# A change to a kernel

A Trainium2 kernel in raw Bass. Each change is traced through the code before it is run; then its result is given, and at the end why.

## The inputs

From the reference program:

~~~python
kernel_name = 'mk_vit_tower_d1_tok_img1024_r4_0c5a11'
~~~

The reference program's inputs, by name, type and shape:

~~~text
x: float32 [16, 3, 96, 96]
L0_tok_weight: float32 [256, 768]
L0_tok_class_token: float32 [1, 1, 256]
L0_tok_pos_embedding: float32 [1, 1, 256]
L0_attn_Wqkv: float32 [256, 768]
L0_attn_Wout: float32 [256, 256]
L0_attn_bout: float32 [256]
L0_ffn_w_q: float32 [256, 512]
L0_ffn_w_k: float32 [256, 512]
L0_ffn_w_gate: float32 [256, 64]
L0_ffn_value_experts: float32 [8, 8, 256, 64]
L0_ffn_output_experts: float32 [8, 8, 64, 256]
~~~

## The kernel

This version passes the check below. Parts that the changes do not touch are left out, as marked.

~~~python
from contextlib import ExitStack
import numpy as np
import concourse.bass as bass
from concourse import mybir
from concourse.alu_op_type import AluOpType as ALU
ACT = mybir.ActivationFunctionType
AX = mybir.AxisListType.X
F32 = mybir.dt.float32
F32R = mybir.dt.float32r
BF16 = mybir.dt.bfloat16
U8 = mybir.dt.uint8
P = 128
B, CH, IMG, PATCH = 16, 3, 96, 16
SIDE = IMG // PATCH
NPATCH = SIDE * SIDE
S = NPATCH + 1
D = 256
KC = D // P
DIN = PATCH * PATCH * CH
DC = DIN // P
T = B * S
GI = 3
G = -(-B // GI)
R = GI * S
RL = -(-R // 16) * 16
TP = G * R
NT = -(-T // P)
HALF = T // 2
NH1, DH1 = 16, 16
PAIRS = NH1 // 2
JP = 4
RT = 2
JS = JP // RT
BI = 4
NB = B // BI
# ... lines 36 to 41 stand in the diff
NMU = C2 * NE // MEU
NMR = 4
TI = [range(t * P // S, (min((t + 1) * P, T) - 1) // S + 1) for t in range(NT)]
TI_MAX = max(len(i) for i in TI)
TROWS = [min(P, T - t * P) for t in range(NT)]
ROUND = 12582912.0
Q_EPS = 1e-5
BIG = 3.0e38
# ... lines 50 to 55 left out
NCONST = _w
def shape_constants():
    c = np.zeros((P, NCONST), np.float32)
    def put(name, a):
        c[:a.shape[0], _C[name][0]:_C[name][0] + a.shape[1]] = a
    r = np.arange(P)
    put("ident", np.eye(P, dtype=np.float32))
    i = ((r % DH1) // 2).astype(np.float32)
    theta = np.power(np.float32(10000.0), np.float32(-2.0) * (i - np.float32(1.0)) / np.float32(DH1))
    ang = (np.arange(S, dtype=np.float32)[None, :] * theta[:, None].astype(np.float32)).astype(np.float32)
    put("cos", np.cos(ang))
    put("sin", np.sin(ang) * np.where(r % 2 == 0, -1.0, 1.0)[:, None].astype(np.float32))
# ... lines 68 to 77 stand in the diff
    rows = np.zeros((3, 2 * R), np.float32)
    rows[0, :R] = 1.0
    rows[1, :R] = np.arange(R) % S == 0
    rows[2, R:] = 1.0
    put("rowsel", rows)
    put("hsel", (np.arange(NH2 * NE)[:, None] // NE == np.arange(NH2)[None, :]).astype(np.float32))
    return c
def bcast(ap, axis, n):
    v = ap.unsqueeze(axis)
    shape = list(v.shape)
    shape[axis] = n
    return v.to_broadcast(shape)
def vit_block(nc, x, tokw, vecs, consts, wqkv, wout, w2, ve, oe, mask_rows, out):
    with ExitStack() as ctx:
        def sem(name):
            return ctx.enter_context(nc.semaphore(name))
        def sbuf(stack, name, shape, dt=F32, side="left"):
            return stack.enter_context(nc.sbuf_tensor(name, shape, dt, side=side))
        cst = sbuf(ctx, "cst", [P, NCONST])
# ... lines 97 to 113 left out
        xhat = sbuf(ctx, "xhat", [R, 2, D])
        first = ExitStack()
        proj = ExitStack()
        wqhi = sbuf(proj, "wqhi", [P, 5, KC, D], F32R, "right")
# ... lines 118 to 125 stand in the diff
        xp = sbuf(tok, "xp", [RL, G, DIN])
        sqjunk = sbuf(tok, "sqjunk", [R, 2, DIN])
        NQB = 3
        qb = sbuf(tok, "qb", [R, NQB, DIN], BF16)
        NQT = 4
        qT = sbuf(tok, "qT", [P, NQT, DC, R + 1], BF16)
        tw = sbuf(tok, "tw", [P, DC * D])
        tern = sbuf(tok, "tern", [P, DC * D], BF16)
        vrow = sbuf(tok, "vrow", [3, D])
        wqraw = sbuf(tok, "wqraw", [P, 5, KC, D])
# ... lines 136 to 141 left out
        iam = sbuf(tok, "iam", [R, G])
        qsc = sbuf(tok, "qsc", [R, G])
        dqs = sbuf(tok, "dqs", [R, G])
        tok.close()
# ... lines 146 to 160 stand in the diff
        first.close()
        last = ctx
        v2 = sbuf(last, "v2", [P, NT, NH2, DH2])
        x2hi = sbuf(ctx, "x2hi", [P, KC, TP], F32R)
        x2lo = sbuf(ctx, "x2lo", [P, KC, TP], F32R)
        h1T = sbuf(last, "h1T", [P, KC, TP])
        ez = sbuf(last, "ez", [P, NT, NH2 * NE])
        gate = sbuf(last, "gate", [P, NT, NH2, NE])
        gtop = sbuf(last, "gtop", [P, NT, NH2])
        geq = sbuf(last, "geq", [P, 2, NH2, NE])
        grk = sbuf(last, "grk", [P, 2, NH2])
        onehot = sbuf(last, "onehot", [P, NT, NH2, NE], U8)
        gm = sbuf(last, "gm", [P, NT, NH2, NE])
        gmThi = sbuf(last, "gmThi", [NH2 * NE, T], F32R)
# ... lines 175 to 190 stand in the diff
        def oe_units(name, n, dt):
            return [sbuf(last, f"{name}{u}", [P, OEU, D], dt) for u in n]
        late = range(NOE, NOR)
        oeraw, oehi, oelo = oe_units("oeraw", [1], F32), oe_units("oehi", late, F32R), oe_units("oelo", late, F32R)
        maskb = sbuf(last, "maskb", [P, NMR, MEU, T], BF16)
# ... lines 196 to 204 left out
        ps = ctx.enter_context(nc.psum_tensor("ps", [P, 8, 512], F32))
# ... lines 206 to 208 left out
        ve_in = [sem(f"ve_in{e}") for e in range(NVR)]
        oe_in = [sem(f"oe_in{e}") for e in range(NOR)]
        mask_out = sem("mask_out")
        mask_in = [sem(f"mask_in{w}") for w in range(NMR)]
# ... lines 213 to 222 stand in the diff
            a, b = _C[name]
            return cst[0:rows, a:b]
        def images(g):
            return min(GI, B - g * GI)
        def split3(pe, o, lhi, llo, rhi, rlo, start, stop):
# ... lines 228 to 240 stand in the diff
            return len([j for j in PJ[:n + 1] if j[0] == "v" or j[3] % 2 == 0])
        def rope_reads(n):
            return QSTEPS * len([j for j in PJ[:n - PJ[n][3] % 2] if j[0] == "qk" and j[3] % 2 == 0]) + 2
        QK2 = [(hf, c, kind) for hf in range(2) for c in range(C2) for kind in "kq"]
# ... lines 245 to 276 left out
        def _(sp):
# ... lines 278 to 280 left out
            sp.dma_start(cst[:, 0:P], consts[:, 0:P]).then_inc(ident_in, 16)
# ... lines 282 to 285 left out
            sp.dma_start(cst[:, P:], consts[:, P:]).then_inc(const_in, 16)
# ... lines 287 to 289 left out
            sp.dma_start(wqraw[:], wqkv).then_inc(wqkv_in, 16)
# ... lines 291 to 294 left out
            def ve_load(e):
                sp.wait_ge(sm["vehi_ready"], e - NVR + 1)
                sp.wait_ge(sm["velo_ready"], e - NVR + 1)
# ... lines 298 to 304 left out
            def mask_load(w):
                if w >= NMR:
                    sp.wait_ge(sm["glo_ready"], MEU * (w - NMR + 1))
                c, e = w * MEU // NE, w * MEU % NE
                for p_ in range(2):
                    r0 = (2 * c + p_) * NE + e
                    sp.dma_start(maskb[p_ * DH2:(p_ + 1) * DH2, w % NMR],
                                 bcast(mask_rows[r0:r0 + MEU], 0, DH2)).then_inc(mask_in[w % NMR], 16)
# ... lines 313 to 322 left out
            sp.wait_ge(sm["s2_ps"], G)
# ... lines 324 to 335 left out
                    sp.wait_ge(sm["out_ready"], 2 * m + hf + 1)
                    sp.dma_start(out[m, :, hf], yo[:, m, hf]).then_inc(out_done, 16)
            sp.wait_ge(out_done, 16 * 2 * KC)
        @block.gpsimd
        def _(pool):
            pool.memset(ones[:], 1.0).then_inc(sm["pool_setup"], 1)
            pool.memset(half_neg[:], -0.5).then_inc(sm["pool_setup"], 1)
            pool.wait_ge(sm["pool_setup"], 2)
            def qkv_lo(b):
                pool.wait_ge(sm["wqhi_ready"], b + 1)
                pool.tensor_tensor(wqlo[:, b], wqraw[:, b], wqhi[:, b].bitcast(F32),
                                   ALU.subtract).then_inc(sm["wqlo_ready"], 1)
            for g in range(G):
                pool.wait_ge(sm["sq_done"], g + 1)
                s_ = slice(g, g + 1)
                pool.tensor_scalar(msq[:, s_], ssq[:, s_], 1.0 / DIN, 1e-6, ALU.mult, ALU.add).then_inc(sm["msq_ready"], 1)
# ... lines 352 to 354 left out
            pool.tensor_copy(gate_sel[:], bcast(cols("hsel", NH2 * NE), 2, DH2)).then_inc(sm["pool_setup"], 1)
            def w2_lo(n):
                pool.wait_ge(sm["w2hi_ready"], n + 1)
                part = slice(n % 2 * W2C // 2, (n % 2 + 1) * W2C // 2)
                pool.tensor_tensor(w2lo[:, n // 2, part], w2raw[:, n // 2, part], w2hi[:, n // 2, part].bitcast(F32),
                                   ALU.subtract).then_inc(sm["w2lo_ready"], 1)
# ... lines 361 to 365 left out
            rstd_of(0, 1)
            for g in range(G - 1):
                pool.wait_ge(sm["xhat_ready"], g + 1 if g + 2 < G else G)
# ... lines 369 to 374 stand in the diff
            for n in range(4):
                pool.wait_ge(sm["den_ps"], max(n - 1, 0) + 1)
                w2_lo(n)
            def ve_lo(e):
                if e >= NVR:
                    pool.wait_ge(sm["ve_ps"], NT * (e - NVR + 1))
                pool.wait_ge(sm["vehi_ready"], e + 1)
                pool.tensor_tensor(velo[:, e % NVR], veraw[:, e % NVR], vehi[:, e % NVR].bitcast(F32),
                                   ALU.subtract).then_inc(sm["velo_ready"], 1)
            for g in range(GI):
                rstd_of(1, g)
            pool.wait_ge(sm["x2lo_ready"], GI)
# ... lines 387 to 391 left out
            def less_max(g):
                k, n = g % 2, C2 * images(g)
                pool.wait_ge(sm["sc_ready"], g + 1)
                pool.tensor_tensor(sc[:, k, 0:n], sc[:, k, 0:n], bcast(mx2[:, k, 0:n], 2, S),
                                   ALU.subtract).then_inc(sm["sub_ready"], 1)
            def probabilities(g):
                k, ni = g % 2, images(g)
                n = C2 * ni
                pool.wait_ge(sm["rs_ready"], g + 1)
                pool.tensor_tensor(prob[:, :, g * R:g * R + ni * S].rearrange("p c (i s) -> p c i s", s=S),
                                   pe2[:, k, 0:n].rearrange("p (c i) s -> p c i s", c=C2),
                                   bcast(rs2[:, k, 0:n].rearrange("p (c i) -> p c i", c=C2), 3, S),
                                   ALU.mult).then_inc(sm["p2_ready"], 1)
# ... lines 405 to 408 left out
            for n in range(NJ):
# ... lines 410 to 417 left out
                if n >= LAST:
                    e, t, h0, h1 = JOBS[n]
                    m, hs = TROWS[t], slice(h0, h1)
                    pool.wait_ge(sm["sel_ready"], n - NT + 1)
                    pool.tensor_tensor(v2[0:m, t, hs], v2[0:m, t, hs], bcast(gtop[0:m, t, hs], 2, DH2),
                                       ALU.mult).then_inc(sm["v2_ready"], 1)
        @block.scalar
        def _(act):
# ... lines 426 to 431 left out
            def round_up(g):
                act.wait_ge(sm["qpar"], g + 1)
                act.activation(xp[0:R, g], xp[0:R, g], ACT.Copy, bias=ROUND,
                               scale=qsc[:, g:g + 1]).then_inc(sm["yround_ready"], 1)
            def quantised_T(g):
# ... lines 437 to 439 left out
                src = ps[:, g % 2, :].bitcast(BF16)[:, 0:DC * (R + 1)].rearrange("p (c t) -> p c t", c=DC)
                act.activation(qT[:, g % NQT, :, 0:R], src[:, :, 0:R], ACT.Copy).then_inc(sm["qT2_sb"], 1)
            def x1_hi(g):
                act.wait_ge(sm["x1T_ps"], g + 1)
                act.activation(x1hi[:, :, g * R:(g + 1) * R],
                               ps[:, 4 + g % 2, 0:KC * R].rearrange("p (c t) -> p c t", c=KC),
                               ACT.Copy).then_inc(sm["x1hi_ready"], 1)
            def wq_hi(b):
                act.wait_ge(wqkv_in, 16)
                act.activation(wqhi[:, b], wqraw[:, b], ACT.Copy).then_inc(sm["wqhi_ready"], 1)
            def w2_hi(n):
                part = slice(n % 2 * W2C // 2, (n % 2 + 1) * W2C // 2)
                act.wait_ge(w2_in, 16)
                act.activation(w2hi[:, n // 2, part], w2raw[:, n // 2, part], ACT.Copy).then_inc(sm["w2hi_ready"], 1)
            def proj_read(n):
                what, a, c, kind = PJ[n]
                if what == "qk" and kind % 2:
                    return
                act.wait_ge(sm["proj1_ps"], n + 1)
                if what == "qk":
# ... lines 460 to 478 stand in the diff
                act.activation(biasb[:], ps[0:R, 7, :].rearrange("p (a d) -> p a d", a=2),
                               ACT.Copy).then_inc(sm["bias_sb"], 1)
            square(0)
# ... lines 482 to 490 left out
            act.activation(tern[:], tw[:], ACT.Copy, bias=-ROUND).then_inc(sm["tern_ready"], 1)
# ... lines 492 to 505 left out
            wq_hi(3)
            x1_hi(1)
            wq_hi(4)
# ... lines 509 to 520 stand in the diff
                if kind == 1 and b >= 1:
# ... lines 522 to 528 stand in the diff
                        src = src.rearrange("p r (c x) -> p r c x", c=KC)
                        dst = ed[:, :, :, 2 * t:2 * t + 2].rearrange("p r c i j s -> p r c (i j s)")
                    act.activation(dst, src, ACT.Exp, scale=DH1 ** -0.5).then_inc(sm["exp_ready"], 1)
# ... lines 532 to 540 stand in the diff
                    act.wait_ge(sm["ve_ps"], NT * (e - NVR + 1))
                act.activation(vehi[:, e % NVR], veraw[:, e % NVR], ACT.Copy).then_inc(sm["vehi_ready"], 1)
            for b in range(NB):
                exps(b, 0)
# ... lines 545 to 547 left out
            def x2_hi(g):
                act.wait_ge(sm["x2T_ps"], g + 1)
                src = ps[:, 2 + g % 2, 0:2 * KC * R].rearrange("p (a c t) -> p a c t", a=2, c=KC)
                act.activation(h1T[:, :, g * R:(g + 1) * R], src[:, 1], ACT.Copy)
                act.activation(x2hi[:, :, g * R:(g + 1) * R], src[:, 0], ACT.Copy).then_inc(sm["x2hi_ready"], 1)
            def exp_gate(t):
                act.wait_ge(sm["gate_ps"], t + 1)
                act.activation(ez[0:TROWS[t], t], ps[0:TROWS[t], t % 2, 0:NH2 * NE], ACT.Exp,
                               scale=-1.0).then_inc(sm["ez_ready"], 1)
            def qk2_evac(n):
                hf, c, kind = QK2[n]
                act.wait_ge(sm["qk2_ps"], n + 1)
                src, col = ps[:, 4 + n % 4, 0:HALF], slice(hf * HALF, (hf + 1) * HALF)
# ... lines 561 to 570 stand in the diff
                elif kind == "gate":
                    exp_gate(n)
                elif kind == "qk":
                    qk2_evac(n)
            def first_expert(g):
                act.wait_ge(sm["ve_ps"], g + 1)
                act.activation(v2[0:TROWS[g], g].rearrange("p a b -> p (a b)"), ps[0:TROWS[g], 4 + g % 4, :],
                               ACT.Copy).then_inc(sm["sel0_ready"], 1)
            def exp2(g):
                act.wait_ge(sm["sub_ready"], g + 1)
                if g >= 2:
                    act.wait_ge(sm["p2_ready"], g - 1)
                n = C2 * images(g)
                act.activation(pe2[:, g % 2, 0:n], sc[:, g % 2, 0:n], ACT.Exp).then_inc(sm["e2_ready"], 1)
            def gmT_evac(g):
                act.wait_ge(sm["gmT_ps"], g + 1)
                act.activation(gmThi[:, g * P:g * P + TROWS[g]], ps[0:NH2 * NE, g % 2, 0:TROWS[g]],
                               ACT.Copy).then_inc(sm["gmThi_ready"], 1)
# ... lines 589 to 595 stand in the diff
                ins.then_inc(sm["ptb_ready"], 1)
            def oe_hi(u):
                act.wait_ge(oe_in[u % NOR], 16 * (u // NOR + 1))
                if u >= NOR:
                    act.wait_ge(sm["main_ps"], OEU * (u - NOR + 1))
                act.activation(oehi[u % NOR][:], oeraw[RAW[u]][:], ACT.Copy).then_inc(sm["oehi_ready"], 1)
# ... lines 602 to 605 left out
            for n in range(2 * C2):
                c, hf = n // 2, n % 2
                act.wait_ge(sm["gateb_ps"], n + 1)
                act.activation(gateb[:, c, hf * HALF:(hf + 1) * HALF], ps[:, hf, 0:HALF],
                               ACT.Copy).then_inc(sm["gateb_ready"], 1)
# ... lines 611 to 619 left out
            def oT_hi(c):
                act.wait_ge(sm["ot_ready"], c)
                if c >= 2:
                    act.wait_ge(sm["glo_ready"], (c - 1) * NE)
                act.activation(oT[:, c % 2, 0], ot[:], ACT.Copy).then_inc(sm["oThi_ready"], 1)
# ... lines 625 to 629 left out
        def _(dve):
            count = {}
            def step(name, ins):
                count[name] = count.get(name, 0) + 1
                ins.then_inc(sm[name], 1)
                dve.wait_ge(sm[name], count[name])
# ... lines 636 to 639 left out
            def quant_scales(groups):
                def each(op):
                    for g in groups:
                        op(slice(g, g + 1)).then_inc(sm["qchain"], 1)
# ... lines 644 to 649 left out
                for g in groups:
                    s_ = slice(g, g + 1)
                    dve.scalar_tensor_tensor(out=qsc[:, s_], in0=rrms[:, s_], scalar=127.0, in1=iam[:, s_],
                                             op0=ALU.mult, op1=ALU.mult).then_inc(sm["qpar"], 1)
# ... lines 654 to 693 left out
            dve.tensor_reduce(small[:, 0:1], tw[:], AX, ALU.add, apply_absolute_value=True).then_inc(sm["wabs"], 1)
# ... lines 695 to 699 left out
            dve.tensor_scalar(tw[:], tw[:], -1.0, ROUND, ALU.max, ALU.add).then_inc(sm["tern_pre"], 1)
# ... lines 701 to 709 left out
            dve.tensor_scalar(dqs[:], amc[:], small[0:R, 3:4], None, ALU.mult).then_inc(sm["dqs_ready"], 1)
# ... lines 711 to 731 left out
            def rope(hf, c, kinds=(0, 2)):
                im = slice(hf * B // 2, (hf + 1) * B // 2)
                def by_image(a):
                    return a.rearrange("p (i s) -> p i s", s=S)
                def many(ins):
                    ins.then_inc(sm["rope_t"], 1)
                    count["rope_t"] = count.get("rope_t", 0) + 1
                cos, sin = bcast(cols("cos"), 1, B // 2), bcast(cols("sin"), 1, B // 2)
                for kind in kinds:
                    n, w = PJ.index(("qk", hf, c, kind)), kind // 2
                    own, other = (by_image(ps[:, PJB[m], 0:HALF]) for m in (n, n + 1))
                    tmp, part = by_image(ropet[:, w]), by_image(ropex[:, w])
                    dve.wait_ge(sm["proj1_ps"], n + 2)
                    many(dve.tensor_tensor(part, other, sin, ALU.mult))
# ... lines 746 to 759 stand in the diff
            rope(1, 0)
            rope(1, 1, (0,))
            causal(0)
            rope(1, 1, (2,))
            dve.wait_ge(sm["proj1_ps"], NPJ)
            dve.memset(yT[:, :, T:TP], 0.0).then_inc(sm["yT_pad"], 1)
            def denominators(b):
# ... lines 767 to 769 left out
                dve.reciprocal(rden[:], ps[:, 5 + 2 * (b % 2), 0:UN * S]).then_inc(sm["rden_ready"], 1)
            def normalise(b):
                dve.wait_ge(sm["rden_ready"], b + 1)
                dve.wait_ge(sm["pv_ps"], b + 1)
                dve.tensor_tensor(yT[:, :, b * BI * S:(b + 1) * BI * S],
                                  ps[:, 4 + 2 * (b % 2), 0:UN * S].rearrange("p (c t) -> p c t", c=KC),
                                  rden[:].rearrange("p (c t) -> p c t", c=KC), ALU.mult).then_inc(sm["yT_ready"], 1)
# ... lines 777 to 814 left out
            def gates(tiles):
                m, n, w = TROWS[tiles[0]], len(tiles), slice(tiles[0], tiles[-1] + 1)
                dve.wait_ge(sm["ez_ready"], tiles[-1] + 1)
                def heads(a):
                    return a.rearrange("p t h e -> p (t h) e")
                z, gt, eq, hot = ez[0:m, w], heads(gate[0:m, w]), heads(geq[0:m, 0:n]), heads(onehot[0:m, w])
                top, first = gtop[0:m, w].rearrange("p t h -> p (t h)"), grk[0:m, 0:n].rearrange("p t h -> p (t h)")
# ... lines 822 to 825 left out
                step("gchain", dve.tensor_tensor(eq, eq, bcast(cols("rank", m), 1, n * NH2), ALU.mult))
                step("gchain", dve.tensor_reduce(first, eq, AX, ALU.max))
                step("gchain", dve.tensor_tensor(hot, eq, bcast(first, 2, NE), ALU.is_equal))
                dve.tensor_tensor(heads(gm[0:m, w]), hot, gt, ALU.mult).then_inc(sm["gm_ready"], 1)
            def row_max(g):
                k, n = g % 2, C2 * images(g)
# ... lines 832 to 839 stand in the diff
                dve.wait_ge(sm["e2_ready"], g + 1)
                if g >= 2:
                    dve.wait_ge(sm["p2_ready"], g - 1)
                step("schain", dve.tensor_reduce(sm2[:, k, 0:n], pe2[:, k, 0:n], AX, ALU.add))
                dve.reciprocal(rs2[:, k, 0:n], sm2[:, k, 0:n]).then_inc(sm["rs_ready"], 1)
# ... lines 845 to 851 left out
            def select(n):
                e, t, h0, h1 = JOBS[n]
                dve.wait_ge(sm["ve_ps"], n + 1)
                if e == 1:
                    dve.wait_ge(sm["sel0_ready"], t + 1)
                else:
                    dve.wait_ge(sm["sel_ready"], n - 2 * NT + 1)
                m = TROWS[t]
                dve.copy_predicated(v2[0:m, t, h0:h1], bcast(onehot[0:m, t, h0:h1, e], 2, DH2),
                                    ps[0:m, JBANK[n], 0:(h1 - h0) * DH2].rearrange("p (a b) -> p a b", b=DH2)).then_inc(
                    sm["sel_ready"], 1)
            def first_chunk(hf):
                col = slice(hf * HALF, (hf + 1) * HALF)
                dve.wait_ge(sm["pv0_ps"], hf + 1)
                if hf == 0:
                    dve.wait_ge(sm["gateb_ready"], 2 * C2)
                step("oT_hi", dve.tensor_tensor(ot[:, col], ps[:, 2 + hf, 0:HALF], gateb[:, 0, col], ALU.mult))
                step("oT_hi", dve.tensor_copy(oT[:, 0, 0, col], ot[:, col]))
                dve.wait_ge(mask_in[0], 32)
                dve.tensor_tensor(gx[:, 0, 0, hf], maskb[:, 0, 0, col], oT[:, 0, 0, col].bitcast(F32),
                                  ALU.mult).then_inc(sm["g_ready"], 1)
# ... lines 873 to 878 stand in the diff
                gate_halves(t)
            for n in range(NT, NJ):
                select(n)
                if n >= LAST + NT and n < LAST + NT + 2:
# ... lines 883 to 895 left out
            for k in range(1, C2 * NE):
                c, w = k // NE, k // MEU
                if k % NE == PV_AT + 3 and c + 1 < C2:
                    o = PVB[c + 1]
                    dve.wait_ge(sm["pv2_ps"], c + 1)
                    dve.tensor_tensor(by_half(ot[:]), ps[:, o:o + 2, 0:HALF], by_half(gateb[:, c + 1]),
                                      ALU.mult).then_inc(sm["ot_ready"], 1)
# ... lines 903 to 914 left out
                dve.tensor_tensor(gx[:, k % NGR].rearrange("p a b t -> p a (b t)"),
                                  bcast(maskb[:, w % NMR, k % MEU], 1, 2), oT[:, c % 2].bitcast(F32),
                                  ALU.mult).then_inc(sm["glo_ready"], 1)
            for m in range(KC):
                for hf in range(2):
                    dve.wait_ge(sm["acc_done"], 2 * m + hf + 1)
                    dve.tensor_tensor(yo[:, m, hf], ps[:, 2 * m + hf, 0:HALF], h1T[:, m, hf * HALF:(hf + 1) * HALF],
                                      ALU.add).then_inc(sm["out_ready"], 1)
        @block.tensor
        def _(pe):
# ... lines 925 to 935 left out
            def qT_there(g):
                pe.wait_ge(sm["qT2_sb"], g + 1)
            def turn_q(g):
# ... lines 939 to 943 left out
                dst = ps[:, g % 2, :].bitcast(BF16)
# ... lines 945 to 958 left out
            def turn_x(g):
                pe.wait_ge(sm["xhat_ready"], g + 1)
                if g >= 2:
                    pe.wait_ge(sm["x1lo_ready"], g - 1)
# ... lines 963 to 966 left out
            WB = (0, 2, 1, 3)
            def bank_free(m):
                if PJ[m][0] == "v" or PJ[m][3] % 2 == 0:
                    pe.wait_ge(sm["act_read"], act_reads(m))
                if PJ[m][0] == "qk":
                    pe.wait_ge(sm["rope_t"], rope_reads(m))
            def proj_job(n):
                what, a, c, kind = PJ[n]
                pe.wait_ge(sm["x1lo_ready"], GI if n < NEARLY else G)
                pe.wait_ge(sm["wqlo_ready"], WB[kind] + 1 if what == "qk" else 5)
# ... lines 977 to 980 left out
                elif PJB[n] >= 4:
                    pe.wait_ge(sm["x1lo_ready"], G)
# ... lines 983 to 986 left out
                if what == "qk":
                    for k in range(KC):
                        wb, tc, col = WB[kind], slice(a * HALF, (a + 1) * HALF), slice(c * P, (c + 1) * P)
# ... lines 990 to 1000 stand in the diff
                if what == "turn":
                    turn_q(n)
                elif what == "total":
# ... lines 1004 to 1010 left out
                else:
                    proj_job(n)
            for n in range(NSTART, NPJ):
# ... lines 1014 to 1019 stand in the diff
                    for n in range(NPJ):
                        if PJB[n] < 4 and n not in PJPREV:
                            bank_free(n)
                for t in range(2):
                    if b + kind:
                        pe.wait_ge(sm["exp_ready"], 4 * b + 2 * kind + t - 1)
                    for ii in range(2):
                        i = b * BI + 2 * t + ii
                        for c in range(KC):
# ... lines 1029 to 1037 stand in the diff
                    pe.wait_ge(sm["act_read"], act_reads(NPJ - 1))
                    pe.wait_ge(sm["rope_t"], rope_reads(NPJ - 1))
                if b >= 2:
                    pe.wait_ge(sm["yT_ready"], b - 1)
                for ii in range(BI):
                    if ii % 2 == 0:
                        pe.wait_ge(sm["en_ready"], 2 * b + ii // 2 + 1)
# ... lines 1045 to 1053 left out
            def denominators(b):
                pe.wait_ge(sm["exp_ready"], 4 * b + 4)
                if b < 2:
                    pe.wait_ge(sm["act_read"], act_reads(NPJ - 1))
                    pe.wait_ge(sm["rope_t"], rope_reads(NPJ - 1))
# ... lines 1059 to 1065 stand in the diff
                if g < NOP:
                    pe.wait_ge(wout_in, 16)
                    pe.wait_ge(sm["yT_ready"], NB - 1)
                else:
# ... lines 1070 to 1076 left out
            def turn_x2(g):
# ... lines 1078 to 1082 left out
                for a in range(2):
                    for c in range(KC):
                        src = (h[:, g] if a else xhat[:, g % 2])[:, c * P:(c + 1) * P]
# ... lines 1086 to 1112 left out
            def qk2_job(n):
                hf, c, kind = QK2[n]
# ... lines 1115 to 1120 left out
                else:
                    pe.wait_ge(sm["qk2_ready"], n - 3)
# ... lines 1123 to 1129 left out
            pe.wait_ge(sm["w2lo_ready"], 4)
# ... lines 1131 to 1140 left out
            def value_job(n):
                e, t, h0, h1 = JOBS[n]
                before = JPREV[n]
                if before < 0:
                    pe.wait_ge(sm["qk2_ready"], 4 * C2 - 4 + n + 1)
                elif before < NT:
                    pe.wait_ge(sm["sel0_ready"], before + 1)
                else:
                    pe.wait_ge(sm["sel_ready"], before - NT + 1)
                if t == 0:
                    pe.wait_ge(sm["velo_ready"], e + 1)
# ... lines 1152 to 1155 left out
                ins.then_inc(sm["ve_ps"], 1)
            def turn_gates(t):
# ... lines 1158 to 1163 left out
                pe.transpose(ps[0:NH2 * NE, t % 2, 0:m], gm[0:m, t].rearrange("p a b -> p (a b)"),
                             cst[0:m, 0:m]).then_inc(sm["gmT_ps"], 1)
            def gate_rows(n):
# ... lines 1167 to 1172 left out
                rows, col = gate_sel[:, 2 * c:2 * c + 2].rearrange("p a b -> p (a b)"), slice(hf * HALF, (hf + 1) * HALF)
                pe.matmul(ps[:, hf, 0:HALF], rows, gmTlo[:, col], start=True, stop=False)
                pe.matmul(ps[:, hf, 0:HALF], rows, gmThi[:, col], start=False, stop=True).then_inc(sm["gateb_ps"], 1)
            def scores2(g):
# ... lines 1177 to 1192 stand in the diff
                if t < 2:
                    pe.wait_ge(sm["gateb_ready"], 2 * C2)
                else:
# ... lines 1196 to 1203 stand in the diff
                for i in TI[t]:
                    kind = (i // (B // 2), t > 0 and i in TI[t - 1], t + 1 < NT and i in TI[t + 1])
                    if runs and runs[-1][0] == kind:
                        runs[-1][1].append(i)
                    else:
                        runs.append((kind, [i]))
# ... lines 1210 to 1217 left out
            def pair_attention(c):
                o = PVB[c]
                if c < 3:
                    pe.wait_ge(sm["sel_ready"], max(m for m in range(NJ) if JBANK[m] in (o, o + 1)) - NT + 1)
                else:
                    pe.wait_ge(sm["ot_ready"], c - 2)
# ... lines 1224 to 1226 left out
                ins.then_inc(sm["pv2_ps"], 1)
            def product(k, m, hf):
                u = k // OEU
                col = slice(m * P, (m + 1) * P)
                return split3(pe, ps[:, 2 * m + hf, 0:HALF], oehi[u % NOR][:, k % OEU, col], oelo[u % NOR][:, k % OEU, col],
                              gx[:, k % NGR, 0, hf], gx[:, k % NGR, 1, hf], k == 0, k == C2 * NE - 1)
            def first_product(hf):
                def operands(m):
                    return ps[:, 2 * m + hf, 0:HALF], slice(m * P, (m + 1) * P)
                if hf == 0:
                    pe.wait_ge(sm["oelo_ready"], 1)
                    pe.wait_ge(sm["ptb_ready"], NT)
                pe.wait_ge(sm["g_ready"], hf + 1)
                for m in range(KC):
                    o, col = operands(m)
                    pe.matmul(o, oelo[0][:, 0, col], gx[:, 0, 0, hf], start=True, stop=False)
                    pe.matmul(o, oehi[0][:, 0, col], gx[:, 0, 0, hf], start=False, stop=False)
                pe.wait_ge(sm["glo_ready" if hf else "g0_ready"], 1)
                for m in range(KC):
                    o, col = operands(m)
# ... lines 1247 to 1249 left out
            for n in range(NJ):
# ... lines 1251 to 1260 left out
                if n in (LAST + NT, LAST + NT + 1):
                    hf = n - LAST - NT
                    for t in range(half_tile + 1) if hf == 0 else range(half_tile + 1, NT):
                        pe.wait_ge(sm["v2_ready"], t + 1)
                        pe.wait_ge(sm["ptb_ready"], t + 1)
                        if t == 0:
                            pe.wait_ge(sm["sc_ready"], G)
                        ins = attend2(0, t, 2)
                    ins.then_inc(sm["pv0_ps"], 1)
# ... lines 1270 to 1273 left out
            for k in range(1, C2 * NE):
                pe.wait_ge(sm["oelo_ready"], k // OEU + 1)
                pe.wait_ge(sm["glo_ready"], k + 1)
# ... lines 1277 to 1285 left out
def kernel(**inputs):
# ... lines 1287 to 1290 left out
    rows = np.zeros((G * GI, S, DIN), np.float32)
    rows[:B, 1:] = patches
    rows = np.concatenate([rows.reshape(G, R, DIN), np.zeros((G, RL - R, DIN), np.float32)], 1)
    tokw = np.asarray(inputs["L0_tok_weight"]).T.reshape(DC, P, D).transpose(1, 0, 2).reshape(P, DC * D)
    vecs = np.concatenate([np.asarray(inputs["L0_tok_pos_embedding"]).reshape(1, D),
                           np.asarray(inputs["L0_tok_class_token"]).reshape(1, D),
                           np.asarray(inputs["L0_attn_bout"]).reshape(1, D)])
# ... lines 1298 to 1304 stand in the diff
    ve = np.asarray(inputs["L0_ffn_value_experts"]).transpose(0, 2, 1, 3)
    ve = ve.reshape(NE, KC, P, NH2 * DH2).transpose(0, 2, 1, 3)
    oe = np.asarray(inputs["L0_ffn_output_experts"]).reshape(NE, C2, 2 * DH2, D).transpose(1, 0, 2, 3)
    oe = oe.reshape(C2, NE // OEU, OEU, P, D).transpose(0, 1, 3, 2, 4).reshape(NOU, P, OEU, D)
    arrays = {"x_rows": rows, "tok_weight": tokw, "vectors": vecs, "constants": shape_constants(),
              "w_qkv": wqkv, "w_out": wout, "w_qkgate": w2, "value_w": ve, "output_w": oe}
# ... lines 1311 to 1319 left out
~~~

## The check

Each version is built for the chip and then run in the instruction-level simulator with its race detector on. The run must end, and the outputs must be finite and agree with the reference within bounds. A version can fail by a data race, a semaphore race, a deadlock, NaN or inf, wrong values, a read of memory that it has not written, or a refusal by the build. The simulator fills memory that was never written with NaN and refuses most reads of bytes that still belong to an earlier tile. The race detector takes semaphore waits and drains, with what follows from them, as order. Queue order serves between TensorE's matmuls and transposes, except in the row-tile case below; on another engine it does not order a compute instruction's write after an earlier compute instruction's read, whatever the distance. It also counts as data races, when nothing orders them, two engines on one PSUM bank and 32-partition quadrant, reads included; two matmuls from different row tiles of one tiling mode into one bank and quadrant; and two Pool instructions in which different Q7 cores both read or both write the same 16 partitions, the cores being counted from each operand's start partition. A wait on an engine's compute instruction covers its earlier compute instructions. Most reads of SBUF or PSUM bytes last written under another tensor's name are refused, padding included.

## Change 1, to the kernel above

~~~diff
--- before.py
+++ after.py
@@ -36,6 +36,7 @@
 UN = KC * BI
 NH2, DH2, NE = 8, 64, 8
 C2 = NH2 // 2
+QR = DH2 + S
 OEU = 4
 NOU = C2 * NE // OEU
 MEU = 2
@@ -68,10 +69,11 @@
     scale2 = DH2 ** -0.5
     put("par", np.stack([(r // DH1) % 2 == 0, (r // DH1) % 2 == 1, (r < DH2) * scale2, (r >= DH2) * scale2]
                     + [r // 32 % JS == j for j in range(JS)], 1))
-    r2, k2 = np.arange(2 * S), np.arange(S)
-    put("keep", ((r2 % S)[:, None] <= k2[None, :]).astype(np.float32))
-    put("cbias", np.where(k2[None, :] > (r2 % S)[:, None], -BIG, 0.0).astype(np.float32))
-    put("blk2", ((r2 // S)[:, None] == np.arange(32)[None, :] // DH1).astype(np.float32))
+    k2 = np.arange(S)
+    key = r % DH2
+    put("keep", ((key < S)[:, None] & (key[:, None] <= k2[None, :])).astype(np.float32))
+    put("cbias", np.where((k2[None, :] > (r % DH2)[:, None]) & (r % DH2 < S)[:, None], -BIG, 0.0).astype(np.float32))
+    put("blk2", ((key < S)[:, None] & ((r // DH2)[:, None] == np.arange(32)[None, :] // DH1)).astype(np.float32))
     put("blk", np.concatenate([(t * P + r)[:, None] // S == t * P // S + np.arange(TI_MAX)[None, :]
                                for t in range(NT)], 1).astype(np.float32))
     put("rank", np.tile(np.arange(NE, 0, -1, dtype=np.float32), (P, 1)))
@@ -118,8 +120,8 @@
         wqlo = sbuf(proj, "wqlo", [P, 5, KC, D], F32R, "right")
         x1hi = sbuf(proj, "x1hi", [P, KC, TP], F32R, "right")
         x1lo = sbuf(proj, "x1lo", [P, KC, TP], F32R, "right")
-        x1hi2 = sbuf(proj, "x1hi2", [P, KC, B, 2, S], F32R, "right")
-        x1lo2 = sbuf(proj, "x1lo2", [P, KC, B, 2, S], F32R, "right")
+        x1hi2 = sbuf(proj, "x1hi2", [P, KC, B, DH2], F32R, "right")
+        x1lo2 = sbuf(proj, "x1lo2", [P, KC, B, DH2], F32R, "right")
         wo = sbuf(first, "wo", [P, KC, D])
         biasb = sbuf(first, "biasb", [R, 2, D])
         tok = ExitStack()
@@ -146,15 +148,15 @@
         ropet = sbuf(first, "ropet", [P, 2, HALF])
         ropex = sbuf(first, "ropex", [P, 2, HALF])
         qun = sbuf(first, "qun", [P, KC, B, JS, S])
-        kun = sbuf(first, "kun", [P, KC, B, 2, S])
+        kun = sbuf(first, "kun", [P, KC, B, QR])
         qrot = sbuf(first, "qrot", [P, KC, B, JS, S])
-        krot = sbuf(first, "krot", [P, KC, B, 2, S])
-        vblk = sbuf(first, "vblk", [2 * S, B, PAIRS, 2, DH1])
+        krot = sbuf(first, "krot", [P, KC, B, QR])
+        vblk = sbuf(first, "vblk", [QR, B, PAIRS, 2, DH1])
         w2raw = sbuf(first, "w2raw", [P, KC, W2C])
         proj.close()
         soft = ExitStack()
-        en = sbuf(soft, "en", [2 * S, 2, 2, RT, KC, 2, JS, S], F32, "right")
-        ed = sbuf(soft, "ed", [2 * S, RT, KC, BI, JS, S], F32, "right")
+        en = sbuf(soft, "en", [QR, 2, 2, RT, KC, 2, JS, S], F32, "right")
+        ed = sbuf(soft, "ed", [QR, RT, KC, BI, JS, S], F32, "right")
         rden = sbuf(soft, "rden", [P, UN * S], F32, "right")
         yT = sbuf(soft, "yT", [P, KC, TP], F32, "right")
         soft.close()
@@ -175,16 +177,16 @@
         gmTlo = sbuf(last, "gmTlo", [NH2 * NE, T], F32R)
         maskT = sbuf(last, "maskT", [NH2 * NE, T], BF16)
         gateb = sbuf(last, "gateb", [P, C2, T])
-        sc = sbuf(last, "sc", [2 * S, 2, C2 * GI, S])
-        pe2 = sbuf(last, "pe2", [2 * S, 2, C2 * GI, S])
-        mx2 = sbuf(last, "mx2", [2 * S, 2, C2 * GI])
-        sm2 = sbuf(last, "sm2", [2 * S, 2, C2 * GI])
-        rs2 = sbuf(last, "rs2", [2 * S, 2, C2 * GI])
-        prob = sbuf(last, "prob", [2 * S, C2, T])
+        sc = sbuf(last, "sc", [QR, 2, C2 * GI, S])
+        pe2 = sbuf(last, "pe2", [QR, 2, C2 * GI, S])
+        mx2 = sbuf(last, "mx2", [QR, 2, C2 * GI])
+        sm2 = sbuf(last, "sm2", [QR, 2, C2 * GI])
+        rs2 = sbuf(last, "rs2", [QR, 2, C2 * GI])
+        prob = sbuf(last, "prob", [QR, C2, T])
         ptb = sbuf(last, "ptb", [P, NT, NH2, TI_MAX, S])
         yo = sbuf(last, "yo", [P, KC, 2, HALF])
         qk = ExitStack()
-        q2 = sbuf(qk, "q2", [P, C2, B, 2, S])
+        q2 = sbuf(qk, "q2", [P, C2, T])
         k2 = sbuf(qk, "k2", [P, C2, T])
         qk.close()
         NOR, NOE = 4, 2
@@ -213,10 +215,10 @@
         out_done = sem("out_done")
         names = """pool_setup ident_ready bias_ps bias_sb wabs tot_ps wscale clip_t tern_pre tern_ready sq_done msq_ready rrms_ready
             qpar dqs_ready amaxed yround_ready qb_ready qT_ps proj_ps h0_ready lnv_ready rstd_ready xhat_ready x1T_ps x1hi_ready
-            x1lo_ready x1_twice wqhi_ready wqlo_ready w2hi_ready w2lo_ready act_read rope_t proj1_ps qT2_sb
+            x1lo_ready x1_apart apart_zero keys_zero vblk_zero wqhi_ready wqlo_ready w2hi_ready w2lo_ready act_read rope_t proj1_ps qT2_sb
             s_ps exp_ready en_ready pv_ps den_ps rden_ready yT_ready yT_pad op_ps h0b_ready h1_ready x2T_ps x2hi_ready
             x2lo_ready qk2_ps qk2_ready gate_ps ez_ready gchain gm_ready gmT_ps gmThi_ready gmTlo_ready maskT_ready gateb_ps gateb_ready
-            s2_ps sc_ready sub_ready e2_ready schain rs_ready p2_ready pt_ps pv0_ps g0_ready pv2_ps ot_ready glo_ready ptb_ready vehi_ready velo_ready ve_ps sel0_ready sel_ready
+            s2_ps sc_ready sub_ready e2_ready schain sc_zero rs_ready p2_ready pt_ps pv0_ps g0_ready pv2_ps ot_ready glo_ready ptb_ready vehi_ready velo_ready ve_ps sel0_ready sel_ready
             v2_ready oT_hi oThi_ready oTlo_ready g_ready main_ps oehi_ready oelo_ready acc_done out_ready qchain lnchain""".split()
         sm = {n: sem(n) for n in names}
         def cols(name, rows=P):
@@ -228,13 +230,14 @@
             pe.matmul(o, llo, rhi, start=start, stop=False)
             pe.matmul(o, lhi, rlo, start=False, stop=False)
             return pe.matmul(o, lhi, rhi, start=False, stop=stop)
-        NV = B // 2
+        NVI = 4
+        NV = B // NVI
         def qk_set(hf, c):
             return [("qk", hf, c, kind) for kind in range(4)]
         PJ = qk_set(0, 0) + qk_set(0, 1) + [("v", m, 0, 0) for m in range(NV // 2)] + qk_set(1, 0)
         PJ += [("v", m, 0, 0) for m in range(NV // 2, NV)] + qk_set(1, 1)
         NPJ, NEARLY = len(PJ), KC * 4
-        PJB = [6, 7, 0, 1] + [2, 3, 4, 5] + [6, 7, 0, 1] + [2, 3, 4, 5] + [6, 7, 0, 1] + [6, 7, 4, 5]
+        PJB = [6, 7, 0, 1] + [2, 3, 4, 5] + [6, 7] + [0, 1, 2, 3] + [4, 5] + [6, 7, 4, 5]
         PJPREV = [max([m for m in range(n) if PJB[m] == PJB[n]], default=-1) for n in range(NPJ)]
         QSTEPS = 5
         def act_reads(n):
@@ -369,6 +372,11 @@
                 qkv_lo(g)
                 if g + 2 < G:
                     rstd_of(0, g + 2)
+            for apart in (x1hi2, x1lo2):
+                pool.memset(apart[:, :, :, S:].bitcast(F32), 0.0).then_inc(sm["apart_zero"], 1)
+            pool.memset(vblk[:].rearrange("p i h a b -> p (i h a b)"), 0.0).then_inc(sm["vblk_zero"], 1)
+            for keys in (kun, krot):
+                pool.memset(keys[:, :, :, S:DH2], 0.0).then_inc(sm["keys_zero"], 1)
             pool.wait_ge(sm["x1lo_ready"], G)
             for g in range(G):
                 pool.tensor_tensor(h[:, g], h[:, g], biasb[:, 1], ALU.add).then_inc(sm["h0b_ready"], 1)
@@ -460,19 +468,18 @@
                     if n == 0:
                         act.wait_ge(sm["qb_ready"], G)
                     im = slice(a * B // 2, (a + 1) * B // 2)
-                    dst, par = (kun, 0) if kind else (qun, 4)
                     src = ps[:, PJB[n], 0:HALF].rearrange("p (i s) -> p i s", s=S)
                     for j in range(2):
-                        ins = act.activation(dst[:, c, im, j], src, ACT.Copy,
-                                             scale=cols("par")[:, par + j:par + j + 1])
+                        dst = kun[:, c, im, DH2 * j:DH2 * j + S] if kind else qun[:, c, im, j]
+                        ins = act.activation(dst, src, ACT.Copy, scale=cols("par")[:, (0 if kind else 4) + j:][:, 0:1])
                 else:
                     if a == 0:
-                        act.wait_ge(sm["wqlo_ready"], 5)
-                    src = ps[0:2 * S, PJB[n], :].rearrange("p (h a b) -> p h a b", a=2, b=DH1)
-                    dst = vblk[:, 2 * a:2 * a + 2].rearrange("p i h a b -> p (i h) a b")
-                    for p_ in range(2):
-                        ins = act.activation(dst[:, :, p_], src[:, :, p_], ACT.Copy,
-                                             scale=cols("blk2", 2 * S)[:, DH1 * p_:DH1 * p_ + 1])
+                        act.wait_ge(sm["vblk_zero"], 1)
+                    for ii in range(2):
+                        src = ps[DH2 * ii:DH2 * ii + S, PJB[n], :].rearrange("p (i a x) -> p i a x", a=2, x=P)
+                        for p_ in range(2):
+                            dst = vblk[DH2 * p_:DH2 * p_ + S, NVI * a + ii:NVI * (a + 1):2, :, p_]
+                            ins = act.activation(dst, src[:, :, p_].rearrange("p i (h d) -> p i h d", d=DH1), ACT.Copy)
                 ins.then_inc(sm["act_read"], 1)
             def bias_rows():
                 act.wait_ge(sm["bias_ps"], 1)
@@ -509,12 +516,11 @@
             for g in range(2, G):
                 x1_hi(g)
                 w2_hi(g - 2)
-            def x1_pairs(hf):
+            def x1_apart(hf):
                 tc, im = slice(hf * HALF, (hf + 1) * HALF), slice(hf * B // 2, (hf + 1) * B // 2)
-                for once, twice in ((x1hi, x1hi2), (x1lo, x1lo2)):
+                for once, apart in ((x1hi, x1hi2), (x1lo, x1lo2)):
                     src = once[:, :, tc].bitcast(F32).rearrange("p c (i s) -> p c i s", s=S)
-                    for p_ in range(2):
-                        act.activation(twice[:, :, im, p_], src, ACT.Copy).then_inc(sm["x1_twice"], 1)
+                    act.activation(apart[:, :, im, 0:S], src, ACT.Copy).then_inc(sm["x1_apart"], 1)
             def exps(b, kind):
                 if kind == 0 and b >= 2:
                     act.wait_ge(sm["pv_ps"], b - 1)
@@ -522,7 +528,7 @@
                     act.wait_ge(sm["den_ps"], b)
                 for t in range(2):
                     act.wait_ge(sm["s_ps"], 4 * b + 2 * kind + t + 1)
-                    src = ps[0:2 * S, 2 * t:2 * t + 2, 0:KC * 2 * JS * S]
+                    src = ps[0:QR, 2 * t:2 * t + 2, 0:KC * 2 * JS * S]
                     if kind == 0:
                         dst = en[:, b % 2, t].rearrange("p r c i j s -> p r (c i j s)")
                     else:
@@ -532,9 +538,9 @@
             for n in range(NPJ):
                 proj_read(n)
                 if n == 2:
-                    x1_pairs(0)
+                    x1_apart(0)
                 elif n == 6:
-                    x1_pairs(1)
+                    x1_apart(1)
             def ve_hi(e):
                 act.wait_ge(ve_in[e % NVR], 16 * (e // NVR + 1))
                 if e >= NVR:
@@ -561,10 +567,7 @@
                 if kind == "k":
                     act.activation(k2[:, c, col], src, ACT.Copy).then_inc(sm["qk2_ready"], 1)
                 else:
-                    for p_ in range(2):
-                        ins = act.activation(q2[:, c, 8 * hf:8 * hf + 8, p_], src.rearrange("p (i s) -> p i s", s=S),
-                                             ACT.Copy, scale=cols("par")[:, 2 + p_:3 + p_])
-                    ins.then_inc(sm["qk2_ready"], 1)
+                    act.activation(q2[:, c, col], src, ACT.Copy, scale=DH2 ** -0.5).then_inc(sm["qk2_ready"], 1)
             for kind, n in D_ORDER:
                 if kind == "turn":
                     x2_hi(n)
@@ -589,7 +592,7 @@
             def spread_p(t):
                 m = TROWS[t]
                 act.wait_ge(sm["pt_ps"], t + 1)
-                src = ps[0:m, t % 2, 0:NH2 * S].rearrange("p (h s) -> p h s", h=NH2)
+                src = ps[0:m, t % 2, :].rearrange("p (h s) -> p h s", h=NH2)[:, :, 0:S]
                 for j in range(len(TI[t])):
                     ins = act.activation(ptb[0:m, t, :, j], src, ACT.Copy,
                                          scale=cols("blk", m)[:, t * TI_MAX + j:t * TI_MAX + j + 1])
@@ -746,14 +749,14 @@
                     dve.wait_ge(sm["act_read"], act_reads(n))
                     step("rope_t", dve.tensor_tensor(tmp, own, cos, ALU.mult))
                     step("rope_t", dve.tensor_tensor(tmp, tmp, part, ALU.add))
-                    dst, par = (krot, 0) if kind else (qrot, 4)
                     for j in range(2):
-                        many(dve.tensor_scalar(dst[:, c, im, j], tmp, cols("par")[:, par + j:par + j + 1], None, ALU.mult))
+                        dst = krot[:, c, im, DH2 * j:DH2 * j + S] if kind else qrot[:, c, im, j]
+                        many(dve.tensor_scalar(dst, tmp, cols("par")[:, (0 if kind else 4) + j:][:, 0:1], None, ALU.mult))
             def causal(b):
                 for t in range(2):
                     dve.wait_ge(sm["exp_ready"], 4 * b + t + 1)
                     v = en[:, b % 2, t].rearrange("p r c i j s -> p (r c i j) s")
-                    dve.tensor_tensor(v, v, bcast(cols("keep", 2 * S), 1, 2 * KC * JP),
+                    dve.tensor_tensor(v, v, bcast(cols("keep", QR), 1, 2 * KC * JP),
                                       ALU.mult).then_inc(sm["en_ready"], 1)
             rope(0, 0)
             rope(0, 1)
@@ -832,8 +835,10 @@
                 dve.wait_ge(sm["s2_ps"], g + 1)
                 if g >= 2:
                     dve.wait_ge(sm["e2_ready"], g - 1)
-                src = ps[0:2 * S, 2 + g % 2, 0:n * S].rearrange("p (u s) -> p u s", s=S)
-                step("schain", dve.tensor_tensor(sc[:, k, 0:n], src, bcast(cols("cbias", 2 * S), 1, n), ALU.add))
+                for p_ in range(2):
+                    rows = slice(DH2 * p_, DH2 * p_ + S)
+                    src = ps[rows, 2 + p_, 0:n * S].rearrange("p (u s) -> p u s", s=S)
+                    step("schain", dve.tensor_tensor(sc[rows, k, 0:n], src, bcast(cols("cbias")[rows], 1, n), ALU.add))
                 dve.tensor_reduce(mx2[:, k, 0:n], sc[:, k, 0:n], AX, ALU.max).then_inc(sm["sc_ready"], 1)
             def row_sum(g):
                 k, n = g % 2, C2 * images(g)
@@ -873,6 +878,7 @@
                 step("oT_hi", dve.tensor_tensor(oT[:, 0, 1, col], ot[:, col], oT[:, 0, 0, col].bitcast(F32), ALU.subtract))
                 dve.tensor_tensor(gx[:, 0, 1, hf], maskb[:, 0, 0, col], oT[:, 0, 1, col].bitcast(F32),
                                   ALU.mult).then_inc(sm["glo_ready" if hf else "g0_ready"], 1)
+            step("sc_zero", dve.memset(sc[:].rearrange("p a u s -> p (a u s)"), 0.0))
             for tiles in GATES:
                 gates(tiles)
             for t in range(NT):
@@ -990,11 +996,13 @@
                         ins = split3(pe, ps[:, PJB[n], 0:HALF], wqhi[:, wb, k, col], wqlo[:, wb, k, col],
                                      x1hi[:, k, tc], x1lo[:, k, tc], k == 0, k == KC - 1)
                 else:
-                    pe.wait_ge(sm["x1_twice"], 4 * (2 * a * 2 // B + 1))
-                    for ii in range(2):
+                    pe.wait_ge(sm["apart_zero"], 2)
+                    pe.wait_ge(sm["x1_apart"], 2 * (a * NVI * 2 // B + 1))
+                    for ii in range(NVI // 2):
+                        i = NVI * a + 2 * ii
                         for k in range(KC):
-                            xh, xl = (x[:, k, 2 * a + ii].rearrange("p a s -> p (a s)") for x in (x1hi2, x1lo2))
-                            ins = split3(pe, ps[0:2 * S, PJB[n], ii * D:(ii + 1) * D], xh, xl,
+                            xh, xl = (x[:, k, i:i + 2].rearrange("p i s -> p (i s)")[:, 0:QR] for x in (x1hi2, x1lo2))
+                            ins = split3(pe, ps[0:QR, PJB[n], ii * D:(ii + 1) * D], xh, xl,
                                          wqhi[:, 4, k], wqlo[:, 4, k], k == 0, k == KC - 1)
                 ins.then_inc(sm["proj1_ps"], 1)
             for what, n in START:
@@ -1014,6 +1022,7 @@
                 proj_job(n)
             def scores(b, kind):
                 late = b * BI * 2 // B + 1
+                pe.wait_ge(sm["keys_zero"], 2)
                 pe.wait_ge(sm["rope_t"], 2 * QSTEPS * KC * late)
                 pe.wait_ge(sm["act_read"], act_reads(PJ.index(("qk", late - 1, KC - 1, 2))))
                 if b == kind == 0:
@@ -1029,9 +1038,9 @@
                             o = (c * 2 + ii) * JS * S
                             for r in range(RT):
                                 rows = slice(r * P // RT, (r + 1) * P // RT)
-                                key = (kun if kind else krot)[rows, c, i].rearrange("p a b -> p (a b)")
+                                key = (kun if kind else krot)[rows, c, i]
                                 qry = (qun if kind else qrot)[rows, c, i].rearrange("p a b -> p (a b)")
-                                ins = pe.matmul(ps[0:2 * S, 2 * t + r, o:o + JS * S], key, qry, start=True, stop=True)
+                                ins = pe.matmul(ps[0:QR, 2 * t + r, o:o + JS * S], key, qry, start=True, stop=True)
                     ins.then_inc(sm["s_ps"], 1)
             def attend(b):
                 if b < 2:
@@ -1059,7 +1068,7 @@
                 if b >= 2:
                     pe.wait_ge(sm["yT_ready"], b - 1)
                 for j in range(JP):
-                    ins = pe.matmul(ps[32 * j:32 * j + 32, 5 + 2 * (b % 2), 0:UN * S], cols("blk2", 2 * S),
+                    ins = pe.matmul(ps[32 * j:32 * j + 32, 5 + 2 * (b % 2), 0:UN * S], cols("blk2", QR),
                                     ed[:, j // JS, :, :, j % JS], start=True, stop=True)
                 ins.then_inc(sm["den_ps"], 1)
             def out_proj(g):
@@ -1177,16 +1186,18 @@
                 if g < 2:
                     pe.wait_ge(sm["x2lo_ready"], G)
                     pe.wait_ge(sm["qk2_ready"], 4 * C2)
-                else:
-                    pe.wait_ge(sm["sc_ready"], g - 1)
+                if g:
+                    pe.wait_ge(sm["sc_ready"], g)
                 ni = images(g)
                 for c in range(C2):
                     for ii in range(ni):
                         i = g * GI + ii
                         tc = slice(i * S, (i + 1) * S)
                         u = c * ni + ii
-                        ins = pe.matmul(ps[0:2 * S, 2 + g % 2, u * S:(u + 1) * S], q2[:, c, i].rearrange("p a b -> p (a b)"), k2[:, c, tc],
-                                        start=True, stop=True)
+                        for p_ in range(2):
+                            rows = slice(DH2 * p_, DH2 * (p_ + 1))
+                            ins = pe.matmul(ps[DH2 * p_:DH2 * p_ + S, 2 + p_, u * S:(u + 1) * S], q2[rows, c, tc], k2[rows, c, tc],
+                                            start=True, stop=True)
                 ins.then_inc(sm["s2_ps"], 1)
             def turn_p(t):
                 pe.wait_ge(sm["p2_ready"], TILE_G[t] + 1)
@@ -1196,8 +1207,8 @@
                     pe.wait_ge(sm["ptb_ready"], t - 1)
                 m = TROWS[t]
                 for c in range(C2):
-                    ins = pe.transpose(ps[0:m, t % 2, c * 2 * S:(c + 1) * 2 * S], prob[:, c, t * P:t * P + m],
-                                       cst[0:2 * S, 0:2 * S])
+                    ins = pe.transpose(ps[0:m, t % 2, c * P:c * P + QR], prob[:, c, t * P:t * P + m],
+                                       cst[0:QR, 0:QR])
                 ins.then_inc(sm["pt_ps"], 1)
             def attend2(c, t, o):
                 m, runs = TROWS[t], []
@@ -1298,7 +1309,8 @@
     w = np.asarray(inputs["L0_attn_Wqkv"])
     wq, wk, wv = w[:, :D], w[:, D:2 * D], w[:, 2 * D:]
     swap = np.arange(D) ^ 1
-    wqkv = np.stack([wq, wk, wq[:, swap], wk[:, swap], wv], 1).reshape(KC, P, 5, D).transpose(1, 2, 0, 3)
+    heads = wv.reshape(D, NH1 // 2, 2, DH1).transpose(0, 2, 1, 3).reshape(D, D)
+    wqkv = np.stack([wq, wk, wq[:, swap], wk[:, swap], heads], 1).reshape(KC, P, 5, D).transpose(1, 2, 0, 3)
     wout = np.asarray(inputs["L0_attn_Wout"]).reshape(KC, P, D).transpose(1, 0, 2)
     w2 = np.concatenate([np.asarray(inputs["L0_ffn_w_q"]), np.asarray(inputs["L0_ffn_w_k"]),
                          np.asarray(inputs["L0_ffn_w_gate"])], 1).reshape(KC, P, -1).transpose(1, 0, 2)
~~~

### Trace

1. Hunks in order (S=37, R=111, G=6, T=592, HALF=296, QR=101).
- `QR` is added; `keep`, `cbias`, `blk2` are keyed on `r % DH2`.
- `x1hi2/x1lo2` become [P,2,16,64], `kun/krot` [P,2,16,101]; `vblk`, `en`, `ed`, `sc`, `pe2`, `mx2`, `sm2`, `rs2`, `prob` get 101 partitions; `q2` becomes [P,4,T].
- Semaphores: `x1_apart` replaces `x1_twice`; `apart_zero`, `keys_zero`, `vblk_zero`, `sc_zero` are new.
- NV=4, NPJ=20, new `PJB`.
- Pool: five memsets.
- ScalarE: `proj_read` destinations, its `wqlo_ready` wait replaced, `x1_apart`, `exps`, `qk2_evac`, `spread_p`.
- VectorE: `rope`, `causal`, `row_max` on banks 2 and 3, the `sc` memset.
- TensorE: value jobs, `scores`, `denominators`, `scores2` in two row halves, `turn_p`.
- Host: `wv` columns permuted.

2. Space. Growth per partition on the left: `kun`, `krot` go from 2·16·74·4=9472 to 12928 bytes, +6912 together. On the right `x1hi2`, `x1lo2` shrink from 9472 to 8192. `q2` shrinks from 18944 to 9472. The total cannot be formed from the printed lines.

3. Do the Pool memsets overwrite live `tok` bytes? `kun`, `krot`, `vblk` are allocated after `tok.close()`, so they alias `xp`, `sqjunk`, `qb`, `qT`, `tw`, `tern`, `wqraw`. The memsets follow the loop over g=0..4, whose last trip waits `xhat_ready >= G` = 6 (g+2=6 is not below G). An `xhat` of group 5 lies downstream of its quantisation, transpose and token matmul, so the ScalarE, VectorE and TensorE users of those buffers are ordered before. `wqraw` is different: its last reader is `qkv_lo(4)` on Pool itself, `pool.tensor_tensor(wqlo[:, b], wqraw[:, b], ...)`, just before the memsets.

4. Is the `vblk` memset ordered after `qkv_lo(4)`? The check states that queue order off TensorE does not order a compute instruction's write after an earlier compute instruction's read. Between `qkv_lo(4)` and `pool.memset(vblk...)` there is no wait: on g=4 `rstd_of(0, g + 2)` is skipped, and the two `apart` memsets only increment. The wait on `xhat_ready >= 6` comes before `qkv_lo(4)` and covers nothing of it. The original ScalarE writer of `vblk` carried `act.wait_ge(sm["wqlo_ready"], 5)` before its first write, which marks `vblk` as overlapping `wqraw`. The first writer is now Pool, and it has no such wait.

5. Do the bytes overlap? Offsets from the common base. `tok`: `xp` 6·768·4=18432; `sqjunk` 6144 → 24576; `qb` 3·768·2=4608 → 29184; `qT` 4·6·112·2=5376 → 34560; `tw` 6144 → 40704; `tern` 3072 → 43776; `vrow` 1024 → 44800; `wqraw` 5·2·256·4=10240 spans 44800–55040, with block b at 44800+2048b. After the change: `ropet`, `ropex` 2368 each → 4736; `qun` 2·16·2·37·4=9472 → 14208; `kun` 12928 → 27136; `qrot` → 36608; `krot` → 49536; `vblk` 16·8·32·4=16384 spans 49536–65920. Line 125 is not printed and may shift `tok`; the old layout tests the sum: there `vblk` began at 4736+4·9472=42624 and covered all of `wqraw`, which agrees with the old wait for 5. In the new layout `vblk` covers the upper part of block 2 (48896–50944), block 3 and block 4 (52992–55040), partitions 0–100. The memset therefore writes bytes that `qkv_lo(4)` read three instructions earlier with no wait between: a write-after-read race on Pool.

6. Could an earlier wait cover some blocks? `xhat_ready >= 6` comes from VectorE, which depends on `rstd_of(0, 5)`, issued on Pool after `qkv_lo(3)`; a wait on that instruction covers earlier Pool ones, so blocks 0–3 may be ordered. Block 4 is read after that wait and stays uncovered. The Trainium skill, "GPSIMD Engine Reference", adds that consecutive Pool instructions are no barrier between the cores; here each core keeps its own partitions, so the finding rests on the detector's rule.

7. `krot` now reaches 44800–49536, over `wqraw` blocks 0–2. VectorE writes it in `rope` after `proj1_ps >= n + 2`. For n=2 that is job 3 (kind 3, `WB[3] + 1` = 4), which waited `wqlo_ready >= 4`, so blocks 0–3 are covered. The Pool memset on `krot[..., 37:64]` touches the same blocks and is covered as in step 6. Its columns are disjoint from 0:37 and 64:101 written by ScalarE and VectorE, and `scores` waits `keys_zero >= 2`.

8. Projection banks. `PJB` has 4+4+2+4+2+4=20 entries for 20 jobs. Jobs 8,9 (values) reuse banks 6,7 from jobs 0,1; jobs 10–13 reuse 0–3; 14,15 reuse 4,5; 16–19 reuse 6,7,4,5. The call of `bank_free(PJPREV[n])` is in lines left out. The condition `n not in PJPREV` with bank below 4 selects jobs 10–13, which `scores(0,0)` frees.

9. `x1_apart` counts. Two increments per half, 4 in all. The wait is 2·(a·8//16+1): a=0,1 give 2, a=2,3 give 4. The pad columns 37:64 come from the memsets under `apart_zero >= 2`. Whether a memset through `bitcast(F32)` is accepted as producer of a float32r matmul operand, the Trainium skill does not say.

10. Value path. Stationary `[128,101]` holds image i at 0:37 and image i+1 at 64:101. The bank holds two pairs × 256 columns, viewed (i=2,a=2,x=128). For a=0, ii=1 the destination images are 1:4:2 = 1,3, matching pair 0's second image and pair 1's second image. The host order puts parity first, then 8 pairs × 16. Copies go from partitions 0 or 64 to 0 or 64, count 37, and rows 37–63 are zero from the memset. Exp rows 37–63 equal 1; `keep` and `blk2` are zero there.

11. `scores2`. Row halves 0:64 and 64:128 write bank 2 (partitions 0–36) and bank 3 (64–100), so different row tiles never share a bank. Both banks are reused on every g, and `sc_ready >= g` follows `row_max(g-1)`'s reads: g=1 waits 1, g=5 waits 5. Other TensorE users of banks 2 and 3 near this phase are placed by lines left out.

12. `sc` rows 37–63 are zeroed by the memset, then max 0, exp 1, sum 37, probability 1/37, finite. `sc` aliases `first` bytes; the memset comes after the second layer-norm chain on VectorE, downstream of attention. `turn_p` writes columns c·128..c·128+101; `spread_p` reads head h at 64h..64h+37, all written.

13. Weighing. The arithmetic, counts and bank use trace through as consistent. The certain fault is step 5: the `vblk` memset overwrites `wqraw` block 4 with no wait on `wqlo_ready`, on every schedule. A build refusal over the float32r memset or space is possible but is not shown by printed lines. The forecast is a data race on Pool, `vblk` against `wqraw`.

Verdict before the run: it fails with a data race (chance of passing: 10 in 100).

### Result

The version failed with a data race.

~~~text
RaceCondition: Single-core race (core 0)
WRITE(vblk) without proper synchronization with prior op READ(wqraw) which is Pool instruction #31, but this WRITE is only synchronized with Pool instructions through #30.
Prior Instruction I-219 :  PL TensorTensor wait:S[wqhi_ready]>=5 out=[dt.float32r@wqlo_set+2048:[[2560, 128], [1, 512]]] in=[dt.float32@wqraw_set+2048:[[2560, 128], [1, 512]], dt.float32@wqhi_set+2048:[[2560, 128], [1, 512]]] op=AluOpType.subtract  update:S[wqlo_ready]++1
Current Instruction I-222 :  PL Memset out=[dt.float32@vblk_set:[[4096, 101], [1, 4096]]] mode=Const constant=0  update:S[vblk_zero]++1
~~~

## Trying a fix

Steps 4 to 6 found this fault: I-219 is `qkv_lo(4)`, whose read of `wqraw` at +2048 elements is block 4 and Pool instruction #31. I-222, the `vblk` memset over 101 partitions, is ordered only through #30. Pool must wait for all five `wqlo_ready` increments before that memset.

~~~diff
--- before.py
+++ after.py
@@ -375,4 +375,5 @@
             for apart in (x1hi2, x1lo2):
                 pool.memset(apart[:, :, :, S:].bitcast(F32), 0.0).then_inc(sm["apart_zero"], 1)
+            pool.wait_ge(sm["wqlo_ready"], 5)
             pool.memset(vblk[:].rearrange("p i h a b -> p (i h a b)"), 0.0).then_inc(sm["vblk_zero"], 1)
             for keys in (kun, krot):
~~~

The fifth `wqlo_ready` increment belongs to `qkv_lo(4)`, so the wait covers every Pool read of `wqraw` before `vblk`, `kun` and `krot` are zeroed. All five increments precede it on Pool and need nothing later, so no deadlock arises. ScalarE inherits the order through `vblk_zero`. No space is added. The remaining risk is a second fault hidden behind the first, such as the `sc` memset over earlier bytes or a left-out bank wait. Chance of passing: 72 in 100.

The patched version passed the check.

The run confirms that the wait orders `qkv_lo(4)` before the memset and the check reported no second fault behind the race; the patched version was not run on a chip. The patch cures the fault and keeps the whole change. It gives up any overlap of the `vblk` memset with the end of `qkv_lo(4)`. The `kun` and `krot` memsets stand behind the same wait, and no other printed place needs mending.

## Why change 1 failed

The deciding rule comes from the check: off TensorE, queue order does not order a compute instruction's write after an earlier compute instruction's read. Before the change `act.wait_ge(sm["wqlo_ready"], 5)` protected these bytes; it guarded ScalarE. The change replaced it by a wait on `vblk_zero` and gave the new first writer on Pool no such wait.

On a chip (not run) likely only the checker objects: the Trainium skill, "GPSIMD Engine Reference", says a core starts the next instruction after finishing its own share, and here it overwrites only its own partitions.

The trace in hindsight. The forecast was right. Steps 4 and 5 decided it, and the byte sums recount correctly.

Step 5 has one false remark: "Line 125 is not printed and may shift `tok`". That line is printed in the diff, `tok = ExitStack()`, and allocates nothing. Step 3 is wrong to list `qT` among the bytes under `kun`, `krot` and `vblk`: by step 5's sums `qT` spans 29184–34560, while `kun` ends at 27136 and `krot` begins at 36608. `qrot` covers it.

The message agrees with step 6 that blocks 0–3 were already ordered. The build accepted the kernel, which settles the doubts of steps 2, 9 and 13 on space and the `bitcast(F32)` memset. The patched version passed, which bears out the rest of the trace's verdict on counts and banks. Steps 8 and 11 rested on left-out lines and said so; step 3's chain to `xhat_ready` and step 12's "second layer-norm chain" rested on them unmarked.

To carry over. When a change makes another instruction the first writer of a buffer that reuses freed SBUF bytes, check that a wait or a drain, directly or through what follows from it, orders that write after the earlier uses of those bytes. For this check, an earlier compute instruction's read on the same engine needs this too before a compute instruction's write, except on TensorE.
